# A change to a kernel

A Trainium2 kernel in raw Bass. Each change is traced through the code before it is run; then its result is given, and at the end why.

## The inputs

From the reference program:

~~~python
kernel_name = 'mk_vit_tower_cls_d1_tok_img768_r4_3d304e'
~~~

The reference program's inputs, by name, type and shape:

~~~text
x: float32 [128, 224, 224, 3]
cls_tok: float32 [1, 1, 192]
L0_tok_W: float32 [3840, 192]
L0_tok_b: float32 [192]
L0_attn_Wq: float32 [192, 192]
L0_attn_Wk: float32 [192, 192]
L0_attn_Wv: float32 [192, 192]
L0_attn_Wo: float32 [192, 192]
L0_attn_anchor_w: float32 [6, 32, 6]
L0_attn_anchors: float32 [6, 6]
L0_attn_lam: float32 [6]
L0_ffn_weight_t: int8 [192, 192]
L0_ffn_bias: float32 [192]
~~~

## The kernel

This version passes the check below. Parts that the changes do not touch are left out, as marked.

~~~python
from contextlib import ExitStack
import concourse.bass as bass
from concourse import mybir
F32 = mybir.dt.float32
F32R = mybir.dt.float32r
BF16 = mybir.dt.bfloat16
I8 = mybir.dt.int8
ALU = mybir.AluOpType
ACT = mybir.ActivationFunctionType
AX_X = mybir.AxisListType.X
B, IMG, CH = 128, 224, 3
PT = 16
G = IMG // PT
HR = PT // 2
D = 192
H, HD = 6, 32
HG = H // 2
NTOK = G * G + 1
TP = NTOK + 1
TC = TP // 2
# ... lines 21 to 25 left out
OW = HG * (HD + 1)
# ... lines 27 to 31 left out
SCALE = HD ** -0.5
ACT_INV = 50.0
EFF = 0.02 * 0.01
MAGIC = 12582912.0
GROUPS = 5
INTERIOR, LEFT, RIGHT = range(3)
# ... lines 38 to 43 stand in the diff
    def plus(self, j):
        return At(self.k, self.r + j, self.mod)
    @property
    def fixed(self):
# ... lines 48 to 62 left out
    def within(self, count):
        return not self.fixed or 0 <= self.n < count
    def reuses(self, slots):
        return not self.fixed or self.n >= slots
    def count(self, per, more):
        return self.k * (self.mod * per) + (self.r * per + more)
# ... lines 69 to 72 left out
def vit_block(nc, x, cls_tok, tok_w, tok_b, wq, wk, wv, wo, anchor_w, anchors, lam, ffn_w, ffn_b, out):
    h_dram = nc.dram_tensor("h_scratch", (B, TP, D), F32).ap()
    xn_dram = nc.dram_tensor("xn_scratch", (B, TP, D), F32).ap()
    x_rows = x.rearrange("(g b) (t q r) w c -> t q b g (r w c)", b=32, q=4, r=QR)
    with ExitStack() as ctx:
        def sb(name, shape, dt=F32, where=ctx):
            return where.enter_context(nc.sbuf_tensor(name, shape, dt))
        def sem(name):
            return ctx.enter_context(nc.semaphore(name))
        banks = [ctx.enter_context(nc.psum_tensor(f"bank{i}", [128, 512], F32)) for i in range(6)]
        o_bank = ctx.enter_context(nc.psum_tensor("o_bank", [128, 2, 512], F32))
        ident = sb("ident", [128, 128])
# ... lines 85 to 93 left out
        h_t = sb("h_t", [B, 2, G + 1, D])
        xn_t = sb("xn_t", [B, G + 1, D])
        stats = sb("stats", [B, 2, G + 1, 6])
        ln = sb("ln", [B, 2, 8, G + 1])
# ... lines 98 to 101 left out
def norm_factors(nc, link, st, v, half):
    link(nc.gpsimd.tensor_tensor(v[0], st[:, :, 1], st[:, :, 4], ALU.add))
    link(nc.gpsimd.tensor_tensor(v[1], st[:, :, 1], st[:, :, 4], ALU.subtract))
    link(nc.gpsimd.tensor_tensor(v[2], st[:, :, 2], st[:, :, 5], ALU.add))
    link(nc.gpsimd.tensor_tensor(v[3], v[1], v[1], ALU.mult))
    link(nc.gpsimd.tensor_scalar(v[4], v[2], 1.0 / D, LN_EPS, ALU.mult, ALU.add))
    link(nc.gpsimd.tensor_scalar(v[5], v[3], 0.25, 0.0, ALU.mult, ALU.add))
    link(nc.gpsimd.tensor_tensor(v[4], v[4], v[5], ALU.add))
    link(nc.gpsimd.tensor_tensor(v[6], v[4], half, ALU.pow))
    link(nc.gpsimd.tensor_scalar(v[7], v[0], -0.5, 0.0, ALU.mult, ALU.add))
def build_tokens(nc, s):
    (ctx, tokens, sb, sem, banks, ident, wa_hi, wa_lo, wb, wb_rest, wo_hi, wo_lo, ffn_w_bf, ffn_bias, minus_half,
     h_dram, xn_dram, x_rows) = (
        s[n] for n in ("ctx", "tokens", "sb", "sem", "banks", "ident", "wa_hi", "wa_lo", "wb", "wb_rest", "wo_hi",
# ... lines 116 to 119 left out
    xt = sb("xt", [128, 2, 2, 3, B], F32, tokens)
    tok_bias = sb("tok_bias", [B, D], F32, tokens)
# ... lines 122 to 124 left out
    an_row = sb("an_row", [DB + 1, H, EA], F32, tokens)
    lam_row = sb("lam_row", [DB + 1, H], F32, tokens)
    kb_row = sb("kb_row", [DB + 1, H, HD], F32, tokens)
# ... lines 128 to 135 left out
    bias = slice(DB, DB + 1)
    aw_row = xt[bias].rearrange("p a m c b -> p (a m c b)")[:, 0:H * HD * EA].rearrange("p (h d e) -> p h d e", h=H, d=HD)
    upper, lower = slice(0, 64), slice(64, 128)
# ... lines 139 to 171 left out
    def crop(row, col, p=slice(0, 128)):
        return e_t[p, row, col]
    K_HEADS = ((0, 2), (2, H))
    def head_first(ap, heads):
        return ap[:, heads[0]:heads[1], :].rearrange("p h d -> p d h")
    def dim_first(ap, heads):
        return ap[:, heads[0] * HD:heads[1] * HD].rearrange("p (d h) -> p d h", d=HD)
# ... lines 179 to 183 left out
    def load_half_row(eng, half, quarters, landed):
        cols = slice(half * HALF, half * HALF + HALF)
# ... lines 186 to 200 left out
    def row_kind(t):
        return TOP if t.fixed and t.n == 0 else BOTTOM if t.fixed and t.n == G - 1 else MID
    def opens(t, j):
        return t.fixed and t.n == 0 and j == 0
    LN_PER = 10
    with nc.Block() as block:
        @block.sync
        def _(sp):
            def load(dst, src, landed):
                sp.dma_start(dst, src).then_inc(landed, 16)
# ... lines 211 to 220 left out
            def step(t):
                if t.fixed and t.n == 0:
                    return
                if t.reuses(2):
                    sp.wait_ge(turned, t.count(G, -G))
                load_row(sp, t, (0, 1))
            rows(sp, step)
            sp.wait_ge(biases_landed, 32)
            at_token = (G - 1) * G + 1
            sp.wait_ge(ln_step, G * LN_PER)
            sp.dma_start(xn_dram[:, at_token:at_token + EARLY, :], xn_t[:, 0:EARLY, :]).then_inc(early_stored, 16)
        @block.tensor
        def _(pe):
            def step(t):
                for j in range(G):
# ... lines 236 to 249 left out
                    col = LEFT if j == 0 else RIGHT if j == G - 1 else INTERIOR
                    for c in range(6):
                        last = pe.matmul(token_bank(p)[:, 0:D], xt[:, p, c // 3, c % 3, :],
                                         e_t[:, row_kind(t), col, c // 3, c % 3, :], start=c == 0, stop=c == 5)
                    last.then_inc(embedded, 1)
# ... lines 255 to 300 left out
        def _(dve):
            def add(out, a, b):
                nc.vector.tensor_tensor(out, a, b, ALU.add).then_inc(crops_made, 1)
            def masked_add(out, pair, mask, p):
                nc.vector.scalar_tensor_tensor(out=out[:, :, 1, :], in0=pair[:, :, 1, :], scalar=mask[p, 0:1],
                                               in1=out[:, :, 1, :], op0=ALU.mult, op1=ALU.add).then_inc(crops_made, 1)
# ... lines 307 to 316 left out
            def turn(t, j):
# ... lines 318 to 321 left out
                for c in range(3):
                    last = nc.vector.transpose(xt[:, p, :, c, :].rearrange("p m (g b) -> p g m b", b=32), pix[:, c])
                last.then_inc(turned, 1)
            def token(t, j):
# ... lines 326 to 334 left out
                nc.vector.tensor_tensor(h_t[:, t.slot, j, :], token_bank(j % 2)[:, 0:D], tok_bias[:],
                                        ALU.add).then_inc(h_made, 1)
# ... lines 337 to 341 left out
            for mask, cols in ((m_right, slice(0, HR)), (m_left, slice(HR, PT))):
                nc.vector.tensor_reduce(out=mask[:], in_=diag[:, :, cols], axis=mybir.AxisListType.XY,
                                        op=ALU.add).then_inc(masks_made, 1)
# ... lines 345 to 347 left out
            nc.vector.tensor_tensor(aw_row, aw_row, an_row[bias].unsqueeze(2).broadcast_to([1, H, HD, EA]), ALU.mult)\
                .then_inc(bias_step, 1)
            dve.wait_ge(bias_step, 1)
            nc.vector.tensor_reduce(out=kb_row[bias], in_=aw_row, axis=AX_X, op=ALU.add).then_inc(bias_step, 1)
            dve.wait_ge(bias_step, 2)
            nc.vector.tensor_tensor(kb_row[bias], kb_row[bias], lam_row[bias].unsqueeze(2).broadcast_to([1, H, HD]),
# ... lines 354 to 356 left out
            for heads in K_HEADS:
                nc.vector.tensor_copy(dim_first(wb_rest[bias, K, :], heads), head_first(kb_row[bias], heads))\
                    .then_inc(bias_step, 1)
            dve.wait_ge(bias_step, 5)
            for heads in K_HEADS:
                nc.vector.tensor_tensor(dim_first(wb_rest[BIAS_LO:BIAS_LO + 1, K, :], heads),
                                        head_first(kb_row[bias], heads),
                                        dim_first(wb_rest[bias, K, :], heads).bitcast(F32),
                                        ALU.subtract).then_inc(bias_step, 1)
            everything = slice(0, 128)
            full, left, right = (crop(MID, col) for col in (INTERIOR, LEFT, RIGHT))
            dve.wait_ge(left_landed, 32)
            add(left_pair, w_of[1], w_of[2])
            dve.wait_ge(right_landed, 32)
            add(right_pair, w_of[3], w_of[4])
            dve.wait_ge(whole_landed, 16)
            dve.wait_ge(crops_made, 2)
            add(left, w_of[0], left_pair)
            dve.wait_ge(crops_made, 3)
            add(full, left, right_pair)
# ... lines 377 to 379 left out
            add(right[:, :, 1:3, :], w_of[0][:, :, 1:3, :], right_pair[:, :, 1:3, :])
            dve.wait_ge(crops_made, 6)
            masked_add(right, left_pair, m_right, everything)
            full, left, right = (crop(TOP, col, upper) for col in (INTERIOR, LEFT, RIGHT))
            add(left, w_of[0][upper], w_of[1][upper])
            dve.wait_ge(crops_made, 8)
            add(full, left, w_of[3][upper])
            dve.wait_ge(crops_made, 9)
            masked_add(left, w_of[3][upper], m_left, upper)
            def step(t):
                for j in range(G):
                    if opens(t, j):
                        dve.wait_ge(x_half[0], 256)
                        turn(t, 0)
                        add(right[:, :, 1:3, :], w_of[0][upper, :, 1:3, :], w_of[3][upper, :, 1:3, :])
# ... lines 395 to 398 left out
                    if j + 1 < G:
                        if t.fixed and t.n == 0 and j + 1 == G // 2:
                            dve.wait_ge(x_half[1], 256)
                        turn(t, j + 1)
                    elif not (t.fixed and t.n == G - 1):
                        dve.wait_ge(x_landed[t.plus(1).slot], row_landed(t.plus(1)))
                        turn(t.plus(1), 0)
                    if t.fixed and t.n == 0:
# ... lines 407 to 415 left out
                    else:
                        token(t.plus(-1), G - 1)
                        measure(t.plus(-1), G - 1)
                    if t.fixed and t.n == 1:
# ... lines 420 to 430 left out
                if t.fixed and t.n == G - 1:
# ... lines 432 to 435 left out
        def _(pool):
            pool.memset(ident[:], 0.0).then_inc(zeroed, 1)
            pool.wait_ge(zeroed, 1)
            pool.affine_select(out=ident[:], in_=ident[:], compare_op=ALU.not_equal, fill=1.0, base=0,
                               pattern=[[-1, 128]], channel_multiplier=1).then_inc(ident_made, 1)
            pool.memset(minus_half[:], -0.5).then_inc(ident_made, 1)
            full, left, right = (crop(BOTTOM, col, lower) for col in (INTERIOR, LEFT, RIGHT))
# ... lines 443 to 448 left out
            nc.gpsimd.tensor_tensor(left, w0, w2, ALU.add).then_inc(bottom_made, 1)
            nc.gpsimd.tensor_tensor(right[:, :, 1:3, :], w0[:, :, 1:3, :], w4[:, :, 1:3, :], ALU.add).then_inc(bottom_made, 1)
# ... lines 451 to 454 left out
            nc.gpsimd.tensor_tensor(full, left, w4, ALU.add).then_inc(bottom_made, 1)
            pool.wait_ge(bottom_made, 5)
            for i, side in enumerate((left, right)):
                nc.gpsimd.tensor_tensor(side[:, :, 1, :], side[:, :, 1, :], pairs[lower, i, :, 1, :], ALU.add)\
# ... lines 459 to 461 left out
            pool.dma_start(h_t[:, 0, G, :], s["cls_tok"][0, 0:1, :].broadcast_to([B, D])).then_inc(cls_landed, 16)
            pool.wait_ge(zeros_made, 1)
            pool.dma_start(h_dram[:, NTOK, :], h_t[:, 1, G, :]).then_inc(pads_stored, 16)
            pool.dma_start(xn_dram[:, NTOK, :], h_t[:, 1, G, :]).then_inc(pads_stored, 16)
            def step(t):
                first = t.fixed and t.n == 0
                last = t.fixed and t.n == G - 1
                T = G + 1 if first else EARLY if last else G
                p = t.slot
                pool.wait_ge(stats_made, t.count(G, EARLY if last else G))
                at_token = t.n * G + 1
                if not last:
# ... lines 474 to 476 left out
                at = [0]
                def link(ins):
                    at[0] += 1
                    ins.then_inc(ln_step, 1)
                    pool.wait_ge(ln_step, t.count(LN_PER, at[0]))
                    pool.sem_inc(passed, 1)
                norm_factors(nc, link, st, v, minus_half[:, 0:T])
                if not first:
                    pool.wait_ge(xn_stored, t.count(16, 16))
                    pool.sem_inc(passed, 1)
                for j in range(T):
                    norm = nc.gpsimd.tensor_scalar(xn_t[:, j, :], h_t[:, p, j, :], ln[:, p, 7, j:j + 1],
                                                   ln[:, p, 6, j:j + 1], ALU.add, ALU.mult)
# ... lines 490 to 492 left out
                if first:
                    pool.dma_start(h_dram[:, 0, :], h_t[:, 0, G, :]).then_inc(cls_landed, 16)
                    pool.dma_start(xn_dram[:, 0, :], xn_t[:, G, :]).then_inc(xn_stored, 16)
                if not last:
# ... lines 497 to 499 left out
def build_attention(nc, s):
    (ctx, attention, sb, sem, banks, ident, wa_hi, wa_lo, wb, wb_rest, wo_hi, wo_lo, ffn_w_bf, ffn_bias, minus_half,
     h_dram, xn_dram, out) = (
        s[n] for n in ("ctx", "attention", "sb", "sem", "banks", "ident", "wa_hi", "wa_lo", "wb", "wb_rest", "wo_hi",
                       "wo_lo", "ffn_w_bf", "ffn_bias", "minus_half", "h_dram", "xn_dram", "out"))
    h_t, xn_t, stats, ln, o_bank = (s[n] for n in ("h_t", "xn_t", "stats", "ln", "o_bank"))
    pads_stored, cls_landed, h_stored, xn_stored, early_stored = s["tokens_stored"]
    NS, NP, NX = 2, 3, 3
# ... lines 508 to 517 stand in the diff
    x_hi = tile("x_hi", [DA, NP, 2, 2, TP], F32R)
# ... lines 519 to 532 stand in the diff
    a_lo = tile("a_lo", [DC, NS, 2, TP], F32R)
    h_in = tile("h_in", [TC, NS, 2, D])
    h1 = tile("h1", [TC, NS, 2, D])
    hb = tile("hb", [TC, NS, 2, D])
# ... lines 537 to 539 left out
    qx_t = tile("qx_t", [DC, NS, 2, TP], BF16)
    y = tile("y", [TC, NS, 2, D])
    S_BANK, T_BANK, MISC = banks[0:2], banks[2], banks[3:6]
    def wide(bank, parts):
        return bank[0:parts, 0:2 * TP].rearrange("p (a n) -> p a n", a=2)
    def rows(bank):
        return bank[0:TC, 0:2 * D].rearrange("p (a n) -> p a n", a=2)
    xn_landed = [sem(f"xn_landed{i}") for i in range(MOD)]
    h_landed = [sem(f"h_landed{i}") for i in range(MOD)]
    stacked = [sem(f"stacked{i}") for i in range(NP)]
    max_landed = [sem(f"max_landed{i}") for i in range(MOD)]
# ... lines 551 to 556 stand in the diff
    xt_done, qk_done, vp_done, scored, mt_done = map(sem, ("xt_done", "qk_done", "vp_done", "scored", "mt_done"))
    st_done, av_done, back_done, at_done, op_done, qt_done, ff_done = map(sem, (
        "st_done", "av_done", "back_done", "at_done", "op_done", "qt_done", "ff_done"))
    xhi_done, qkhi_done, v_done, exp_done, mrow_done, ot_done, ahi_done, qxt_done = map(sem, (
        "xhi_done", "qkhi_done", "v_done", "exp_done", "mrow_done", "ot_done", "ahi_done", "qxt_done"))
    xlo_done, qklo_done, max_done, mpart_done, alo_done = map(sem, (
        "xlo_done", "qklo_done", "max_done", "mpart_done", "alo_done"))
# ... lines 564 to 569 stand in the diff
        first, last = 2 * MOD, B - 8
        assert first % MOD == last % MOD == 0
        for i in range(-5, first):
            step(At(0, i, MOD))
        with eng.Fori(first // MOD, last // MOD) as k:
            for r in range(MOD):
                step(At(k, r, MOD))
        for i in range(last, B + 4):
            step(At(0, i, MOD))
    def pair_of(i):
        return i.plus(3 if i.r % 2 else 2)
    with nc.Block() as block:
        @block.sync
        def _(sp):
            def stack(p, dst, row, heads, src):
                sp.dma_start(dst[row * HD:(row + 1) * HD, p.pair, heads[0]:heads[1], :, :].bitcast(F32),
                             src.bitcast(F32)).then_inc(stacked[p.pair], 16)
            def load_xn(n):
                if n.reuses(NX):
                    sp.wait_ge(xt_done, n.count(1, 1 - NX))
                by_chunk = xn_dram[n.n].rearrange("(c p) d -> p c d", p=TC)
                sp.dma_start(xn_in[:, n.slot % NX, :, 0:D], by_chunk).then_inc(xn_landed[n.slot], 16)
                sp.dma_start(xn_in[:, n.slot % NX, :, D:DA + 2 * DB], by_chunk[:, :, DA:D]).then_inc(xn_landed[n.slot], 16)
            def step(i):
                f, p, a, c, k, ahead = i.plus(5), pair_of(i), i.plus(1), i.plus(-1), i.plus(-4), i.plus(7)
                if i.fixed and i.n == -5:
                    load_xn(f)
                    load_xn(f.plus(1))
                if ahead.within(B):
                    load_xn(ahead)
                if p.within(B) and i.r % 2:
                    q_first, q_last, k_first = (0, 4), (4, H), (0, SPLIT)
                    q_rows, k_rows = slice(0, SPLIT * HD), slice(SPLIT * HD, BLOCK)
                    sp.wait_ge(qkhi_done, p.pair_count(3, 1))
                    stack(p, q_st, 0, q_first, qk_hi[:, 0, :])
                    stack(p, q_st, 1, q_first, qk_hi[:, 0, :])
                    sp.wait_ge(qklo_done, p.pair_count(3, 1))
                    stack(p, q_st, 2, q_first, qk_lo[:, 0, :])
                    sp.wait_ge(qkhi_done, p.pair_count(3, 2))
                    stack(p, q_st, 0, q_last, qk_hi[q_rows, 1, :])
                    stack(p, q_st, 1, q_last, qk_hi[q_rows, 1, :])
                    stack(p, k_st, 0, k_first, qk_hi[k_rows, 1, :])
                    stack(p, k_st, 2, k_first, qk_hi[k_rows, 1, :])
                    sp.wait_ge(qklo_done, p.pair_count(3, 2))
                    stack(p, q_st, 2, q_last, qk_lo[q_rows, 1, :])
                    stack(p, k_st, 1, k_first, qk_lo[k_rows, 1, :])
                elif p.within(B):
                    k_last = (SPLIT, H)
                    sp.wait_ge(qkhi_done, p.pair_count(3, 3))
                    stack(p, k_st, 0, k_last, qk_hi[:, 2, :])
                    stack(p, k_st, 2, k_last, qk_hi[:, 2, :])
                    sp.wait_ge(qklo_done, p.pair_count(3, 3))
                    stack(p, k_st, 1, k_last, qk_lo[:, 2, :])
                if k.within(B):
                    sp.wait_ge(y_done, k.count(1, 1))
                    sp.dma_start(out[k.n, 0:TC, :], y[:, k.two, 0, :]).then_inc(y_stored[k.slot], 16)
                    sp.dma_start(out[k.n, TC:NTOK, :], y[0:NTOK - TC, k.two, 1, :]).then_inc(y_stored[k.slot], 16)
                if c.within(B):
                    if c.reuses(NS):
                        sp.wait_ge(h1_done, c.count(1, 1 - NS))
# ... lines 630 to 635 stand in the diff
            sp.dma_start(h_dram[:, (G - 1) * G + 1:NTOK, :], h_t[:, LAST, 0:G, :]).then_inc(last_row_stored, 16)
            sp.wait_ge(last_row_xn, G - EARLY)
            sp.dma_start(xn_dram[:, (G - 1) * G + 1 + EARLY:NTOK, :], xn_t[:, EARLY:G, :]).then_inc(last_row_stored, 16)
            sp.wait_ge(last_row_stored, 32)
            sp.wait_ge(pads_stored, 32)
            sp.wait_ge(cls_landed, 32)
            for p in range(2):
                sp.wait_ge(h_stored[p], 16 * (G // 2 - p))
            sp.wait_ge(xn_stored, 16 * G)
            sp.wait_ge(early_stored, 16)
            images(sp, step)
            for n in range(B - MOD, B):
                sp.wait_ge(y_stored[n % MOD], 32 * (n // MOD + 1))
        @block.tensor
        def _(pe):
            def turn(bank, src, at, width):
                for ic in range(2):
                    for c in range(2):
                        last = pe.transpose(bank[0:width, ic * TP + c * TC:ic * TP + (c + 1) * TC],
                                            src[:, at, c, ic * width:(ic + 1) * width], ident[0:TC, 0:TC])
                return last
# ... lines 657 to 661 left out
            def project_block(bank, p, block):
                cols = slice(block * BLOCK, (block + 1) * BLOCK)
# ... lines 664 to 666 left out
                for i, (weights, inputs) in enumerate(pairs):
                    last = pe.matmul(wide(bank, BLOCK), weights[:, Q:K + 1, :].rearrange("p w n -> p (w n)")[:, cols], inputs,
                                     start=i == 0, stop=i == len(pairs) - 1)
                last.then_inc(qk_done, 1)
            def project_values(bank, n):
                for c in range(2):
                    pairs = products(n, V, slice(0, D), slice(c * TC, (c + 1) * TC))
                    for i, (weights, inputs) in enumerate(pairs):
                        last = pe.matmul(bank[0:TC, c * D:(c + 1) * D], inputs, weights, start=i == 0,
                                         stop=i == len(pairs) - 1)
                return last
            def project_output(bank, n):
                for c in range(2):
                    acc = bank[0:TC, c * D:(c + 1) * D]
                    for ic in range(2):
# ... lines 682 to 685 left out
                        last = pe.matmul(acc, lo, wo_hi[:, ic, :], start=False, stop=ic == 1)
                return last
            def score(n, h):
                if h == 0:
                    pe.wait_ge(stacked[n.pair], n.landed(192))
                if n.reuses(1) or h >= 2:
                    pe.wait_ge(max_done, n.count(H, h - 1))
                for c in range(2):
                    last = pe.matmul(S_BANK[h % 2][0:TC, c * TP:(c + 1) * TP],
                                     q_st[0:ST, n.pair, h, n.two, c * TC:(c + 1) * TC], k_st[0:ST, n.pair, h, n.two, :],
                                     start=True, stop=True)
# ... lines 697 to 702 stand in the diff
                for c in range(2):
                    last = pe.matmul(T_BANK[0:TC, c * TP:(c + 1) * TP],
                                     k_st[:, n.pair, h, n.two, c * TC:(c + 1) * TC], q_st[:, n.pair, h, n.two, :],
# ... lines 706 to 730 stand in the diff
                has_f, has_a, has_b, has_c, has_e, has_g, has_k = (n.within(B) for n in (f, a, b, c, e, g, k))
                p, odd = pair_of(i), i.r % 2 == 1
                has_p = p.within(B)
                if has_a:
                    score(a, 0)
                    score(a, 1)
                if has_p and odd:
# ... lines 738 to 744 stand in the diff
                        pe.wait_ge(qxt_done, k.count(1, 1))
                    elif has_g:
                        pe.wait_ge(h1_done, g.count(1, 1))
                    elif p.plus(-2).within(B):
# ... lines 749 to 751 left out
                elif has_p:
                    if f.plus(-1).within(B):
                        pe.wait_ge(xhi_done, f.count(1, 0))
                        pe.wait_ge(xlo_done, f.count(1, 0))
                    else:
# ... lines 757 to 762 stand in the diff
                    pe.wait_ge(qxt_done, k.count(1, 1))
                    if has_b:
                        pe.wait_ge(v_done, b.count(1, 1))
                    elif k.plus(-1).within(B):
                        pe.wait_ge(y_done, k.count(1, 0))
                    for cc in range(2):
                        for ic in range(2):
                            last = pe.matmul(MISC[1][0:TC, cc * D:(cc + 1) * D],
                                             qx_t[:, k.two, ic, cc * TC:(cc + 1) * TC], ffn_w_bf[:, ic, :],
# ... lines 772 to 779 stand in the diff
                    attend(c)
                if has_b:
                    score_t(b, 0)
                if has_a:
                    score(a, 3)
                if has_e:
                    pe.wait_ge(ahi_done, e.count(1, 1))
                    pe.wait_ge(alo_done, e.count(1, 1))
                    if has_p and (odd or not has_k):
                        pe.wait_ge(qkhi_done, p.pair_count(3, 2))
                        pe.wait_ge(qklo_done, p.pair_count(3, 2))
                    elif has_k:
                        pe.wait_ge(qxt_done, k.count(1, 1))
                    project_output(MISC[0], e).then_inc(op_done, 1)
# ... lines 794 to 799 stand in the diff
                    if has_p:
                        pe.wait_ge(qkhi_done, p.pair_count(3, 1 if odd else 3))
                        pe.wait_ge(qklo_done, p.pair_count(3, 1 if odd else 3))
                    elif f.plus(-1).within(B):
# ... lines 804 to 808 left out
                if has_b:
                    score_t(b, 2)
# ... lines 811 to 817 left out
                if has_c:
                    pe.wait_ge(norm_done, c.count(1, 1))
                    turn(o_bank[:, 0, :], att, c.two, DC).then_inc(at_done, 1)
                if has_a:
                    score(a, 5)
                if has_b:
                    score_t(b, 3)
                if has_a:
                    if has_k:
                        pe.wait_ge(y_done, k.count(1, 1))
                    elif has_b:
                        pe.wait_ge(v_done, b.count(1, 1))
                    project_values(MISC[1], a).then_inc(vp_done, 1)
                if has_b:
                    score_t(b, 4)
                if has_a:
                    pe.wait_ge(mpart_done, a.count(2, 2))
                    if not has_c and has_b:
                        pe.wait_ge(mrow_done, b.count(1, 1))
                    for cc in range(2):
# ... lines 838 to 845 stand in the diff
            def copy(dst, src, done, **affine):
                nc.scalar.activation(dst, src, ACT.Copy, **affine).then_inc(done, 1)
            def exps(n, h):
                act.wait_ge(st_done, n.count(H, h + 1))
                if h == 0 and n.reuses(NS):
                    act.wait_ge(av_done, n.count(1, 1 - NS))
                nc.scalar.activation(probs[:, n.two, h, :, :], wide(T_BANK, TC), ACT.Exp).then_inc(exp_done, 1)
            def high(p, block, bank):
                act.wait_ge(qk_done, p.pair_count(3, block + 1))
                if block == 0 and p.reuses(2):
                    before = p.plus(-2)
                    act.wait_ge(stacked[before.pair], before.landed(192))
                nc.scalar.activation(qk_hi[:, block, :], bank[:, 0:2 * TP], ACT.Copy).then_inc(qkhi_done, 1)
            def step(i):
                f, a, b, c, e, g, k = (i.plus(j) for j in (5, 1, 0, -1, -2, -3, -4))
                has_f, has_a, has_b, has_c, has_e, has_g, has_k = (n.within(B) for n in (f, a, b, c, e, g, k))
                p, odd = pair_of(i), i.r % 2 == 1
# ... lines 863 to 880 stand in the diff
                    exps(b, 2)
                if has_f:
                    act.wait_ge(xt_done, f.count(1, 1))
                    if f.reuses(MOD):
                        act.wait_ge(vp_done, f.count(1, 1 - MOD))
                    copy(x_hi[:, f.pair, f.two, :, :], wide(MISC[2], DA), xhi_done)
                if has_b:
                    exps(b, 3)
                if has_c:
                    act.wait_ge(at_done, c.count(1, 1))
                    if c.reuses(NS):
                        act.wait_ge(op_done, c.count(1, 1 - NS))
                    copy(a_hi[:, c.two, :, :], wide(o_bank[:, 0, :], DC), ahi_done)
                if has_b:
                    exps(b, 4)
                if has_a:
                    act.wait_ge(mt_done, a.count(1, 1))
                    if a.reuses(NS):
                        before = a.plus(-NS)
                        act.wait_ge(max_landed[before.slot], before.landed(16))
                    copy(max_rows[:, a.two, :], o_bank[0:2 * H, 1, 0:TP], mrow_done)
                if has_g:
                    act.wait_ge(qt_done, g.count(1, 1))
                    if g.reuses(NS):
                        act.wait_ge(ff_done, g.count(1, 1 - NS))
                    copy(qx_t[:, g.two, :, :], wide(MISC[0], DC), qxt_done, bias=-MAGIC)
                if has_a:
# ... lines 908 to 915 stand in the diff
            def maxima(n, h):
                dve.wait_ge(scored, n.count(H, h + 1))
                if h == 0 and n.reuses(NS):
# ... lines 919 to 924 stand in the diff
                    before = p.plus(-2)
                    dve.wait_ge(stacked[before.pair], before.landed(192))
                nc.vector.tensor_tensor(qk_lo[:, block, :], bank[:, 0:2 * TP], qk_hi[:, block, :].bitcast(F32),
                                        ALU.subtract).then_inc(qklo_done, 1)
            def step(i):
                f, a, b, c, e, g, k = (i.plus(j) for j in (5, 1, 0, -1, -2, -3, -4))
                has_f, has_a, has_b, has_c, has_e, has_g, has_k = (n.within(B) for n in (f, a, b, c, e, g, k))
                p, odd = pair_of(i), i.r % 2 == 1
                has_p = p.within(B)
# ... lines 934 to 943 stand in the diff
                    low(p, 1, MISC[0])
                if has_k:
                    dve.wait_ge(ff_done, k.count(1, 1))
                    dve.wait_ge(hb_done, k.count(1, 1))
                    if k.reuses(NS):
                        before = k.plus(-NS)
                        dve.wait_ge(y_stored[before.slot], before.landed(32))
                    nc.vector.scalar_tensor_tensor(out=y[:, k.two, :, :], in0=rows(MISC[1]), scalar=EFF,
                                                   in1=hb[:, k.two, :, :], op0=ALU.mult, op1=ALU.add)\
                        .then_inc(y_done, 1)
                if has_g:
                    dve.wait_ge(ln2_step, g.count(LN2_PER, LN2_PER))
                    nc.vector.tensor_scalar(qx[:, g.two, :, :], qx[:, g.two, :, :], ACT_INV, MAGIC, ALU.mult,
                                            ALU.add).then_inc(quant_done, 1)
# ... lines 958 to 962 left out
                if has_e:
                    dve.wait_ge(op_done, e.count(1, 1))
                    dve.wait_ge(h_landed[e.slot], e.landed(16))
                    if e.reuses(NS):
                        dve.wait_ge(hb_done, e.count(1, 1 - NS))
                    nc.vector.tensor_tensor(h1[:, e.two, :, :], rows(MISC[0]), h_in[:, e.two, :, :],
# ... lines 969 to 982 stand in the diff
                    maxima(a, 5)
                    dve.wait_ge(max_done, a.count(H, H))
                    if a.reuses(NS):
                        dve.wait_ge(mt_done, a.count(1, 1 - NS))
                    nc.vector.tensor_copy(max_parts[:, a.two, :, 0:H], neg_max[:, a.two, :, :]).then_inc(mpart_done, 1)
                    dve.wait_ge(mpart_done, a.count(2, 1))
                    nc.vector.tensor_tensor(max_parts[:, a.two, :, H:2 * H], neg_max[:, a.two, :, :],
                                            max_parts[:, a.two, :, 0:H].bitcast(F32),
                                            ALU.subtract).then_inc(mpart_done, 1)
                if has_e:
                    dve.wait_ge(h1_done, e.count(1, 1))
                    for cc in range(2):
                        last = nc.vector.bn_stats(st2[:, e.two, cc, :], h1[:, e.two, cc, :])
                    last.then_inc(st2_done, 1)
                if has_f:
                    dve.wait_ge(xhi_done, f.count(1, 1))
                    if f.reuses(MOD):
                        dve.wait_ge(vp_done, f.count(1, 1 - MOD))
                    for ic, rows_in in enumerate((DA, DB)):
                        last = nc.vector.tensor_tensor(x_lo[0:rows_in, f.pair, f.two, ic, :],
                                                       wide(MISC[2], rows_in)[:, ic, :],
                                                       x_hi[0:rows_in, f.pair, f.two, ic, :].bitcast(F32), ALU.subtract)
                    last.then_inc(xlo_done, 1)
                if has_c:
                    dve.wait_ge(ahi_done, c.count(1, 1))
                    if c.reuses(NS):
# ... lines 1009 to 1017 stand in the diff
                                        ln[:, LAST, 6, j:j + 1], ALU.add, ALU.mult).then_inc(last_row_xn, 1)
            for im in range(2):
                nc.vector.memset(x_lo[DB:BIAS_LO + 1, :, im, 1, :].bitcast(F32), 1.0).then_inc(consts, 1)
            images(dve, step)
# ... lines 1022 to 1035 stand in the diff
                at = [0]
                def link(ins):
                    at[0] += 1
                    ins.then_inc(ln2_step, 1)
                    pool.wait_ge(ln2_step, e.count(LN2_PER, at[0]))
                    pool.sem_inc(passed, 1)
                norm_factors(nc, link, st, v, minus_half[0:TC, 0:2])
                if e.reuses(NS):
                    pool.wait_ge(qt_done, e.count(1, 1 - NS))
                    pool.sem_inc(passed, 1)
# ... lines 1046 to 1051 stand in the diff
                ins.then_inc(last_row_ln, 1)
                pool.wait_ge(last_row_ln, made[0])
# ... lines 1054 to 1060 stand in the diff
_OUTS = [((B, NTOK, D), "float32")]
def kernel(**inputs):
    import numpy as _np
    import concourse.bacc as _bacc
# ... lines 1065 to 1068 left out
    for name in _INS:
        a = _np.ascontiguousarray(inputs[name])
        if name == "L0_tok_W":
            a = a.reshape(4, 2, 2, PT, GROUPS, CH, D).transpose(0, 2, 3, 5, 1, 4, 6).reshape(4, 2, 3, TH, 2, GROUPS, D)
            a = _np.ascontiguousarray(a.transpose(0, 1, 3, 5, 4, 2, 6).reshape(128, GROUPS, 2, 3, D)[:, RAW_ORDER])
        if name in ("L0_attn_Wq", "L0_attn_Wk", "L0_attn_Wv"):
            a = a.T
            if name != "L0_attn_Wv":
                at = 4 if name == "L0_attn_Wq" else 2
                heads = a.reshape(D, H, HD).transpose(0, 2, 1)
# ... lines 1079 to 1084 stand in the diff
        arrays[f"in_{name}_dram"] = a
        args.append(nc.dram_tensor(f"in_{name}_dram", a.shape, _mybir.dt.from_np(a.dtype), kind="ExternalInput").ap())
    for i, (shape, dtype) in enumerate(_OUTS):
        dt = _mybir.dt.from_np(_np.dtype(dtype))
# ... lines 1089 to 1092 left out
~~~

## The check

Each version is built for the chip and then run in the instruction-level simulator with its race detector on. The run must end, and the outputs must be finite and agree with the reference within bounds. A version can fail by a data race, a semaphore race, a deadlock, NaN or inf, wrong values, a read of memory that it has not written, or a refusal by the build. The simulator fills memory that was never written with NaN and refuses most reads of bytes that still belong to an earlier tile. The race detector takes semaphore waits and drains, with what follows from them, as order. Queue order serves between TensorE's matmuls and transposes, except in the row-tile case below; on another engine it does not order a compute instruction's write after an earlier compute instruction's read, whatever the distance. It also counts as data races, when nothing orders them, two engines on one PSUM bank and 32-partition quadrant, reads included; two matmuls from different row tiles of one tiling mode into one bank and quadrant; and two Pool instructions in which different Q7 cores both read or both write the same 16 partitions, the cores being counted from each operand's start partition. A wait on an engine's compute instruction covers its earlier compute instructions. Most reads of SBUF or PSUM bytes last written under another tensor's name are refused, padding included.

## Change 1, to the kernel above

~~~diff
--- before.py
+++ after.py
@@ -38,6 +38,7 @@
 Q, K, V, O = range(4)
 RAW_ORDER = (1, 3, 0, 2, 4)
 EARLY = 8
+HEAD_AT = (0, 1, 4, 2, 3, 5)
 class At:
     def __init__(self, k, r, mod):
         self.k, self.r, self.mod = k, r, mod
@@ -508,10 +509,9 @@
     MOD = 2 * NP
     BLOCK = 4 * HD
     ST = 3 * HD
-    HP = H // 2
+    TILE = 4 * HD
     SPLIT = H - 4
-    TW = 64
-    OR = TW + HD + 1
+    NO_SCORE = -1e30
     def tile(name, shape, dt=F32):
         return sb(name, shape, dt, attention)
     xn_in = tile("xn_in", [TC, NX, 2, DA + 2 * DB])
@@ -519,14 +519,17 @@
     x_lo = tile("x_lo", [DA, NP, 2, 2, TP], F32R)
     qk_hi = tile("qk_hi", [BLOCK, 3, 2 * TP], F32R)
     qk_lo = tile("qk_lo", [BLOCK, 3, 2 * TP], F32R)
-    q_st = tile("q_st", [ST + 2, NP, H, 2, TP], F32R)
-    k_st = tile("k_st", [ST + 2, NP, H, 2, TP], F32R)
-    vals = tile("vals", [TC, NS, 2, H, TW])
+    q_st = tile("q_st", [ST + 3, NP, H, 2, TP], F32R)
+    k_st = tile("k_st", [ST + 3, NP, H, 2, TP], F32R)
+    vals = tile("vals", [TC, NS, 2, H, HD])
+    pick = tile("pick", [TC, HG, HD])
     neg_max = tile("neg_max", [TC, NS, 2, H])
     max_parts = tile("max_parts", [TC, NS, 2, 2 * H], F32R)
     max_rows = tile("max_rows", [2 * H, NS, TP], F32R)
     probs = tile("probs", [TC, NS, H, 2, TP])
-    o_t = tile("o_t", [OR, NS, HP, TP])
+    key_rows = tile("key_rows", [ST + 3, TP])
+    key_sum = tile("key_sum", [TC, NS, H, TP])
+    o_t = tile("o_t", [TILE, NS, 2, TP])
     inv_sum = tile("inv_sum", [TC, NS, 2, H])
     att = tile("att", [TC, NS, 2, D])
     a_hi = tile("a_hi", [DC, NS, 2, TP], F32R)
@@ -551,6 +554,8 @@
     y_stored = [sem(f"y_stored{i}") for i in range(MOD)]
     consts = sem("consts")
     ones_made = sem("ones_made")
+    rows_made = sem("rows_made")
+    no_score_made = sem("no_score_made")
     last_row_ln = sem("last_row_ln")
     last_row_xn = sem("last_row_xn")
     last_row_stored = sem("last_row_stored")
@@ -564,6 +569,7 @@
     sum_done, norm_done, h1_done, st2_done, quant_done, y_done = map(sem, (
         "sum_done", "norm_done", "h1_done", "st2_done", "quant_done", "y_done"))
     ln2_step, hb_done, passed = sem("ln2_step"), sem("hb_done"), sem("passed2")
+    pool_sums, dve_sums = sem("pool_sums"), sem("dve_sums")
     LN2_PER = 11
     LAST = (G - 1) % 2
     def images(eng, step):
@@ -630,6 +636,8 @@
                     sp.dma_start(h_in[:, c.two, :, :], h_dram[c.n].rearrange("(c p) d -> p c d", p=TC))\
                         .then_inc(h_landed[c.slot], 16)
                 if a.within(B):
+                    if a.fixed and a.n == 0:
+                        sp.wait_ge(no_score_made, 1)
                     sp.wait_ge(mrow_done, a.count(1, 1))
                     sp.dma_start(q_st[ST:ST + 2, a.pair, :, a.two, :].bitcast(F32), max_rows[:, a.two, :].bitcast(F32))\
                         .then_inc(max_landed[a.slot], 16)
@@ -697,6 +705,8 @@
                 last.then_inc(scored, 1)
             def score_t(n, h):
                 if h == 0:
+                    if n.fixed and n.n == 0:
+                        pe.wait_ge(ones_made, 1)
                     pe.wait_ge(max_landed[n.slot], n.landed(16))
                 if n.reuses(1) or h >= 1:
                     pe.wait_ge(exp_done, n.count(H, h))
@@ -706,25 +716,36 @@
                                      start=True, stop=True)
                 last.then_inc(st_done, 1)
             def attend(n):
-                pe.wait_ge(exp_done, n.count(H, H))
+                def add_values(at, col, kc):
+                    h = HEAD_AT[at]
+                    kk = TC if kc == 0 else NTOK - TC
+                    pe.matmul(o_bank[at % 4 * HD:(at % 4 + 1) * HD, 0, col:col + TP], vals[0:kk, n.two, kc, h, :],
+                              probs[0:kk, n.two, h, kc, :], start=kc == 0, stop=kc == 1)
+                pe.wait_ge(exp_done, n.count(H, H - 1))
                 pe.wait_ge(v_done, n.count(1, 1))
-                if n.reuses(1):
-                    pe.wait_ge(norm_done, n.count(1, 0))
-                for p in range(HP):
-                    for kc in range(2):
-                        kk = TC if kc == 0 else NTOK - TC
-                        for half in range(2):
-                            h = 2 * p + half
-                            last = pe.matmul(o_bank[half * TW:(half + 1) * TW, p // 2, (p % 2) * TP:(p % 2 + 1) * TP],
-                                             vals[0:kk, n.two, kc, h, :], probs[0:kk, n.two, h, kc, :],
-                                             start=kc == 0, stop=kc == 1)
+                for kc in range(2):
+                    for at in range(4):
+                        add_values(at, 0, kc)
+                for j in range(HG):
+                    if j == 0:
+                        pe.wait_ge(exp_done, n.count(H, H))
+                        pe.wait_ge(pool_sums, n.count(2, 2))
+                    if j < 2:
+                        for at in (4, 5):
+                            add_values(at, TP, j)
+                    else:
+                        pe.wait_ge(dve_sums, n.count(1, 1))
+                    for side in range(2):
+                        to = (2 + side) * HD
+                        last = pe.matmul(o_bank[to:to + HD, 0, TP:2 * TP], pick[:, j, :],
+                                         key_sum[:, n.two, HEAD_AT[side * HG + j], :], start=j == 0, stop=j == HG - 1)
                 last.then_inc(av_done, 1)
             def turn_back(n):
-                pe.wait_ge(ot_done, n.count(2, 2))
+                pe.wait_ge(ot_done, n.count(1, 1))
                 for c in range(2):
-                    for p in range(HP):
-                        last = pe.transpose(o_bank[0:TC, c, 2 * TW * p:2 * TW * p + OR],
-                                            o_t[:, n.two, p, c * TC:(c + 1) * TC], ident[0:OR, 0:OR])
+                    for t in range(2):
+                        last = pe.transpose(o_bank[0:TC, 1, (2 * c + t) * TILE:(2 * c + t + 1) * TILE],
+                                            o_t[:, n.two, t, c * TC:(c + 1) * TC], ident[:, :])
                 last.then_inc(back_done, 1)
             def step(i):
                 f, a, b, c, e, g, k = (i.plus(j) for j in (5, 1, 0, -1, -2, -3, -4))
@@ -738,7 +759,7 @@
                     pe.wait_ge(xhi_done, p.count(1, 2))
                     pe.wait_ge(xlo_done, p.count(1, 2))
                     project_block(MISC[2], p, 0)
-                if has_c:
+                if has_c and (odd or not has_p):
                     score_t(c, 5)
                 if has_p and odd:
                     if has_k:
@@ -757,6 +778,8 @@
                         pe.wait_ge(qkhi_done, p.pair_count(3, 1))
                         pe.wait_ge(qklo_done, p.pair_count(3, 1))
                     project_block(MISC[2], p, 2)
+                    if has_c:
+                        score_t(c, 5)
                 if has_a:
                     score(a, 2)
                 if has_k:
@@ -772,8 +795,6 @@
                                              start=ic == 0, stop=ic == 1)
                     last.then_inc(ff_done, 1)
                 if has_c:
-                    if has_b:
-                        pe.wait_ge(mrow_done, b.count(1, 1))
                     if has_e:
                         pe.wait_ge(ahi_done, e.count(1, 1))
                         pe.wait_ge(alo_done, e.count(1, 1))
@@ -794,6 +815,8 @@
                 if has_b:
                     score_t(b, 1)
                 if has_c:
+                    if has_b:
+                        pe.wait_ge(mrow_done, b.count(1, 1))
                     turn_back(c)
                 if has_f:
                     pe.wait_ge(xn_landed[f.slot], f.landed(32))
@@ -838,8 +861,7 @@
                         last = pe.transpose(o_bank[0:2 * H, 1, cc * TC:(cc + 1) * TC],
                                             max_parts[:, a.two, cc, :].bitcast(F32), ident[0:TC, 0:TC])
                     last.then_inc(mt_done, 1)
-            pe.wait_ge(consts, 4)
-            pe.wait_ge(ones_made, 1)
+            pe.wait_ge(consts, 6)
             images(pe, step)
         @block.scalar
         def _(act):
@@ -863,18 +885,19 @@
                 has_p = p.within(B)
                 if has_p and odd:
                     high(p, 0, MISC[2])
-                if has_c:
+                if has_c and (odd or not has_p):
                     exps(c, 5)
                 if has_p and odd:
                     high(p, 1, MISC[0])
                 elif has_p:
                     high(p, 2, MISC[2])
+                    if has_c:
+                        exps(c, 5)
                 if has_c:
                     act.wait_ge(av_done, c.count(1, 1))
                     if c.reuses(NS):
                         act.wait_ge(back_done, c.count(1, 1 - NS))
-                    copy(o_t[:, c.two, 0:2, :], o_bank[0:OR, 0, 0:2 * TP].rearrange("p (a n) -> p a n", a=2), ot_done)
-                    copy(o_t[:, c.two, 2, :], o_bank[0:OR, 1, 0:TP], ot_done)
+                    copy(o_t[:, c.two, :, :], wide(o_bank[:, 0, :], TILE), ot_done)
                 if has_b:
                     exps(b, 0)
                     exps(b, 1)
@@ -908,8 +931,11 @@
                     act.wait_ge(vp_done, a.count(1, 1))
                     if a.reuses(NS):
                         act.wait_ge(av_done, a.count(1, 1 - NS))
-                    copy(vals[:, a.two, :, :, 0:HD],
+                    copy(vals[:, a.two, :, :, :],
                          MISC[1][0:TC, 0:2 * D].rearrange("p (c h d) -> p c h d", c=2, h=H), v_done)
+            act.wait_ge(rows_made, 2)
+            copy(k_st[ST:ST + 3, :, :, :, :].rearrange("p a h s n -> p (a h s) n"),
+                 key_rows[ST:ST + 3, :].unsqueeze(1).broadcast_to([3, 2 * NP * H, TP]), ones_made)
             images(act, step)
         @block.vector
         def _(dve):
@@ -919,6 +945,12 @@
                     dve.wait_ge(mpart_done, n.count(2, 2 - 2 * NS))
                 nc.vector.tensor_reduce(out=neg_max[:, n.two, :, h], in_=wide(S_BANK[h % 2], TC)[:, :, 0:NTOK],
                                         axis=AX_X, op=ALU.max, negate=True).then_inc(max_done, 1)
+            def add_keys(n):
+                dve.wait_ge(exp_done, n.count(H, H))
+                if n.reuses(NS):
+                    dve.wait_ge(av_done, n.count(1, 1 - NS))
+                nc.vector.tensor_tensor(key_sum[:, n.two, 4:H, :], probs[:, n.two, 4:H, 0, :], probs[:, n.two, 4:H, 1, :],
+                                        ALU.add).then_inc(dve_sums, 1)
             def low(p, block, bank):
                 dve.wait_ge(qkhi_done, p.pair_count(3, block + 1))
                 if block == 0 and p.reuses(2):
@@ -934,10 +966,14 @@
                 if has_a:
                     maxima(a, 0)
                     maxima(a, 1)
+                if has_c and not (has_p and not odd):
+                    add_keys(c)
                 if has_p and odd:
                     low(p, 0, MISC[2])
                 elif has_p:
                     low(p, 2, MISC[2])
+                    if has_c:
+                        add_keys(c)
                 if has_a:
                     maxima(a, 2)
                 if has_p and odd:
@@ -969,14 +1005,15 @@
                                             ALU.add).then_inc(h1_done, 1)
                 if has_c:
                     dve.wait_ge(back_done, c.count(1, 1))
-                    heads = o_bank[0:TC, :, 0:H * TW].rearrange("p c (h w) -> p c h w", w=TW)
+                    heads = o_bank[0:TC, 1, :].rearrange("p (c h w) -> p c h w", c=2, w=HD)
                     inv = inv_sum[:, c.two, :, :]
-                    nc.vector.reciprocal(inv, heads[:, :, :, HD]).then_inc(sum_done, 1)
+                    nc.vector.reciprocal(inv.rearrange("p c (a j) -> p c a j", a=2), heads[:, :, H:H + 2, 0:HG])\
+                        .then_inc(sum_done, 1)
                     dve.wait_ge(sum_done, c.count(1, 1))
                     if c.reuses(NS):
                         dve.wait_ge(at_done, c.count(1, 1 - NS))
                     nc.vector.tensor_tensor(att[:, c.two, :, :].rearrange("p c (h d) -> p c h d", h=H),
-                                            heads[:, :, :, 0:HD], inv.unsqueeze(3).broadcast_to([TC, 2, H, HD]),
+                                            heads[:, :, 0:H, :], inv.unsqueeze(3).broadcast_to([TC, 2, H, HD]),
                                             ALU.mult).then_inc(norm_done, 1)
                 if has_a:
                     maxima(a, 4)
@@ -1009,9 +1046,10 @@
                         dve.wait_ge(op_done, c.count(1, 1 - NS))
                     nc.vector.tensor_tensor(a_lo[:, c.two, :, :], wide(o_bank[:, 0, :], DC),
                                             a_hi[:, c.two, :, :].bitcast(F32), ALU.subtract).then_inc(alo_done, 1)
-            nc.vector.memset(vals[:], 0.0).then_inc(consts, 1)
+            nc.vector.memset(pick[:], 0.0).then_inc(consts, 1)
             dve.wait_ge(consts, 1)
-            nc.vector.memset(vals[:, :, :, :, HD:HD + 1], 1.0).then_inc(consts, 1)
+            for j in range(HG):
+                nc.vector.memset(pick[:, j, j:j + 1], 1.0).then_inc(consts, 1)
             dve.wait_ge(last_row_ln, 9)
             for j in range(EARLY, G):
                 nc.vector.tensor_scalar(xn_t[:, j, :], h_t[:, LAST, j, :], ln[:, LAST, 7, j:j + 1],
@@ -1022,14 +1060,27 @@
         @block.gpsimd
         def _(pool):
             def step(i):
-                e = i.plus(-2)
+                b, e = i, i.plus(-2)
+                def add_keys(first):
+                    pool.wait_ge(exp_done, b.count(H, first + 2))
+                    if first == 0 and b.reuses(NS):
+                        pool.wait_ge(av_done, b.count(1, 1 - NS))
+                    heads = slice(first, first + 2)
+                    nc.gpsimd.tensor_tensor(key_sum[:, b.two, heads, :], probs[:, b.two, heads, 0, :],
+                                            probs[:, b.two, heads, 1, :], ALU.add).then_inc(pool_sums, 1)
+                if b.within(B):
+                    add_keys(0)
                 if not e.within(B):
+                    if b.within(B):
+                        add_keys(2)
                     return
                 pool.wait_ge(h1_done, e.count(1, 1))
                 if e.reuses(NS):
                     pool.wait_ge(y_done, e.count(1, 1 - NS))
                 nc.gpsimd.tensor_tensor(hb[:, e.two, :, :], h1[:, e.two, :, :],
                                         ffn_bias[:].unsqueeze(1).broadcast_to([TC, 2, D]), ALU.add).then_inc(hb_done, 1)
+                if b.within(B):
+                    add_keys(2)
                 pool.wait_ge(st2_done, e.count(1, 1))
                 st = st2[:, e.two, :, :]
                 v = [ln2[:, e.two, j, :] for j in range(9)]
@@ -1046,6 +1097,11 @@
                 for cc in range(2):
                     nc.gpsimd.tensor_scalar(qx[:, e.two, cc, :], h1[:, e.two, cc, :], v[7][:, cc:cc + 1],
                                             v[6][:, cc:cc + 1], ALU.add, ALU.mult).then_inc(ln2_step, 1)
+            pool.memset(key_rows[ST:ST + 3, :], 1.0).then_inc(rows_made, 1)
+            pool.wait_ge(rows_made, 1)
+            pool.affine_select(out=key_rows[ST:ST + 3, 0:NTOK], in_=key_rows[ST:ST + 3, 0:NTOK], compare_op=ALU.is_ge,
+                               fill=0.0, base=1, pattern=[[0, NTOK]], channel_multiplier=-1).then_inc(rows_made, 1)
+            pool.wait_ge(rows_made, 2)
             made = [0]
             def link_last(ins):
                 made[0] += 1
@@ -1054,7 +1110,7 @@
             norm_factors(nc, link_last, stats[:, LAST, EARLY:G, :], [ln[:, LAST, i, EARLY:G] for i in range(8)],
                          minus_half[:, 0:G - EARLY])
             pool.wait_ge(last_row_xn, G - EARLY)
-            pool.memset(k_st[ST:ST + 2, :, :, :, :].bitcast(F32), 1.0).then_inc(ones_made, 1)
+            pool.memset(q_st[ST:ST + 3, :, :, :, :].bitcast(F32), NO_SCORE).then_inc(no_score_made, 1)
             images(pool, step)
 _INS = ["x", "cls_tok", "L0_tok_W", "L0_tok_b", "L0_attn_Wq", "L0_attn_Wk", "L0_attn_Wv", "L0_attn_Wo",
         "L0_attn_anchor_w", "L0_attn_anchors", "L0_attn_lam", "L0_ffn_weight_t", "L0_ffn_bias"]
@@ -1079,6 +1135,7 @@
                 a = _np.concatenate([heads[:, :, :at].reshape(D, -1), heads[:, :, at:].reshape(D, -1)], axis=1)
             a = _np.ascontiguousarray(_np.stack([a[0:DA], _np.concatenate([a[DA:D], a[DA:D]])], axis=1))
         if name == "L0_attn_Wo":
+            a = a.reshape(D, H, HD)[:, HEAD_AT, :].reshape(D, D)
             a = _np.ascontiguousarray(a.T.reshape(2, DC, D).transpose(1, 0, 2))
         if a.dtype == _np.int8:
             a = a.view(_np.int32)
~~~

### Trace

1. Hunks in order.
 - `HEAD_AT` is a position-to-head order.
 - `TILE`=128 and `NO_SCORE` are new. `HP`, `TW`, `OR` go.
 - `q_st`/`k_st` grow to 99 partitions. `vals` loses its ones column.
 - `pick`, `key_rows` and `key_sum` are new. `o_t` becomes [128,2,2,198].
 - New semaphores: `rows_made`, `no_score_made`, `pool_sums`, `dve_sums`.
 - SP waits `no_score_made` at image 0. PE's `ones_made` wait moves into `score_t`.
 - `attend`/`turn_back` get a new layout: bank 0 for sums and values, bank 1 for the turned result.
 - `score_t(c,5)`/`exps(c,5)` move on even steps. The `mrow_done` wait moves to before `turn_back`.
 - `consts` goes 4 to 6. ACT writes the `k_st` tail rows.
 - DVE gets `add_keys`, new `heads` views and `pick` memsets.
 - Pool gets `add_keys`, `key_rows` and the `q_st` memset.
 - The host permutes Wo.

2. Output placement. With H=6, HD=32, TP=198, positions 0..3 (heads 0,1,4,2) go to partitions 32*at, columns 0:198. Positions 4,5 (heads 3,5) go to partitions 0:64, columns 198:396. The sums go to partitions 64:96 and 96:128, columns 198:396. Largest column is 396, inside 512. Every quadrant and column that `wide(o_bank[:, 0, :], TILE)` reads is written, because `pick[:, j, :]` has M=32 and fills its whole quadrant.

3. Do open groups clear each other's bits? On the Trainium skill's PSUM page a starting matmul clears its bank in only the quadrants it writes. Positions 0..3 run kc 0 then 1, one quadrant each, and finish before positions 4,5 start in quadrants 0,1. Clearing bits leaves finished data alone. The sums are one group per quadrant, in 2 and 3. Each j adds into a bit set by j=0. No partial is lost. K is 98 or 99 from partition 0 everywhere, so no second row tile appears; output starts 0/32/64/96 are legal column tiles.

4. Do sums match heads? Row j of side s comes from `HEAD_AT[side * HG + j]`: j=0 heads 0,2; j=1 heads 1,3; j=2 heads 4,5. `pool_sums` 2n+2 covers heads 0..3 before j=0, and `dve_sums` n+1 covers `4:H` before j=2. The first wait, `exp_done` 6n+5, covers heads 0..4, which includes 0,1,4,2. The sixth precedes heads 3 and 5. Right.

5. Turned form. The transpose of 128 x 99 gives 99 x 128 at columns (2c+t)*128, up to 512, exactly bank 1. The view `(c h w)` has h=8: h 0..5 are positions, h 6,7 the sums with w 0..2. The reciprocal's [99,2,2,3] matches `inv` split as a=2, j=3, index 3a+j = position. `att` is thus in position order, and Wo's input columns are taken by `[:, HEAD_AT, :]` before `a.T`. The projection is consistent.

6. Pad key. `key_sum` now includes partition 98 of chunk 1, key 197. Is its probability zero? `affine_select` keeps where 1-p >= 0, so row 2 becomes 0 on columns 0:197, while column 197 keeps 1 in all three rows. ACT copies that to `k_st[96:99]`. `q_st[98]` holds -1e30, so real keys add 0 and the pad key adds -1e30; exp gives 0. This takes p as counted from the operand's first partition; the Trainium skill does not say, and nothing printed contradicts it. The values stay finite. The old 98-row `kk` still guards the value matmuls.

7. First reads. `k_st` tail: Pool memset, `rows_made` 1, select, `rows_made` 2, ACT copy, `ones_made`, PE wait in `score_t(0,0)`. `score` reads only `0:ST`, so it needs none of this. `q_st` tail: Pool memset, then `no_score_made`; SP waits before the first max DMA; PE waits `max_landed`, which carries the memset too. The stack DMAs touch partitions 0..95, disjoint. `pick`: memset, wait 1, three memsets; with two `x_lo` memsets `consts` ends at 6, PE's wait. `vals` is now wholly written by ACT's copy.

8. Pool core conflicts. The `key_rows` operands all start at 96, so the cores agree, and a wait separates them. `key_sum` and `probs` start at 0.

9. WAR on `key_sum`, `probs` and `vals`. Image n writes slot n%2. Pool's `add_keys(0)` and DVE's `add_keys` wait `av_done` n-1, meaning image n-2 is done. Pool's heads 2,3 come after that wait on the same queue. ACT rewrites `probs` after `av_done` n-1; does that cover the Pool and DVE reads of it? PE waited `pool_sums` and `dve_sums` before `av_done`, so yes.

10. Bank 0. `attend(c)` dropped the `norm_done` wait, which protected DVE's read of both banks. Bank 0's last readers are now `a_hi` and `a_lo` of image e; `ahi_done`/`alo_done` waits stay under `has_e`. The `turn` into bank 0 follows `turn_back`, which waited `ot_done`. `ot_done` is now one per image, and the wait is `count(1,1)`.

11. Bank 1. The max transpose of b was written last step and read by ACT's `mrow` copy; `turn_back` now follows `mrow_done` b. DVE's read of the previous image ended at last step's `norm_done` wait on PE. This step's `norm_done` wait precedes `mt`. When `has_c` is false, the `mrow_done` b wait at `mt` still stands. Ordered.

12. Deadlock on an odd middle step i? PE: `project_block(0)`, `score_t(c,5)`, block 1. ACT: high 0, `exps(c,5)`, high 1. DVE: maxima 0,1, `add_keys(c)`, low 0. `score_t(c,5)` needs only `exp_done` of head 4. Even step: PE block 2 then `score_t`; ACT high 2 then exp; DVE low 2 then add. All three conditions agree, also with no p.

13. Pool cycle? `attend(c)` at step i needs Pool's step i-1 `add_keys(2)`, behind `h1_done(i-3)` from DVE at i-1, fed by `op_done` at PE i-1. Its `exp_done` 6b+4 needs `score_t(b,3)` of step i-1, which wants nothing later from Pool. `quant` for g at step i uses ln2 from Pool step i-1. No loop. First trip i=0: e=-2, so both adds run in the early return. At the tail b is out of range and e alone runs.

14. Space: `vals` -3072, `pick` +384, `key_rows` +792, `key_sum` +9504, `o_t` -1584, net +6024 bytes. Attention tiles come to about 156 KB, and shared ones, partly unprinted, are estimated at 50 KB, roughly 207 of 213 KB. This looks to fit, though the total cannot be formed exactly.

15. Operands: DVE's reciprocal and multiply take one PSUM input each; Pool touches only SBUF; the ACT copy covers 3 partitions from 96. DVE's two `probs` inputs start in one quadrant.

16. No fault was found. The riskiest access is the unmasked pad key in `key_sum`, closed by `NO_SCORE` in `q_st[98]` with the select's column limit `0:NTOK`; next is the bank 1 overwrite, closed by `mrow_done` before `turn_back`. Leftover doubt is space and the select's partition origin. The forecast is a pass.

Verdict before the run: it passes the check (chance of passing: 79 in 100).

### Result

The version passed the check. It also gave the right result on a Trainium2 chip.

## Why change 1 passed

A near version failed with a data race:

~~~text
RaceCondition: Serialization hazard (Pool instruction with Q7 core 0 reading SBUF partitions 96-111 then Pool instruction with Q7 core 6 reading SBUF partitions 96-111): the earlier instruction is Pool instruction #366 and engine Pool is only synchronized with Pool instructions through #365 when the current instruction issues; two Q7 cores both reading, or both writing, the same 16 SBUF partitions at the same time can corrupt data and hang the Pool engine (seen on trn2 hardware). Make the Pool engine wait for the earlier instruction's completion before it issues the current one.
Earlier instruction:
[cut]
~~~

From that version to this one:

~~~diff
--- before.py
+++ after.py
@@ -1102,4 +1102,5 @@
             pool.affine_select(out=key_rows[ST:ST + 3, 0:NTOK], in_=key_rows[ST:ST + 3, 0:NTOK], compare_op=ALU.is_ge,
                                fill=0.0, base=1, pattern=[[0, NTOK]], channel_multiplier=-1).then_inc(rows_made, 1)
+            pool.wait_ge(rows_made, 2)
             made = [0]
             def link_last(ins):
~~~

The riskiest place is the new Pool set-up. `pool.affine_select` works on `key_rows[ST:ST + 3, 0:NTOK]`, which starts at partition 96. In a Pool compute instruction the cores are counted from the operand's start partition, so core 0 serves partitions 96 to 98. The next Pool compute instruction is the first in `norm_factors`. It reads `stats[:, LAST, EARLY:G, :]` from partition 0, so core 6 serves 96 to 111.

The buffers differ, so no data dependency orders the pair. The message states the deciding rule: two Q7 cores both reading, or both writing, the same 16 partitions need a completion wait between them. The GPSIMD skill page says that consecutive Pool instructions are no barrier between cores.

`pool.wait_ge(rows_made, 2)` after the select supplies that wait. Without it the run reported core 0 and then core 6 reading 96-111, with Pool synchronized only through #365. The cut message names no operands. That #366 is the select and that the later one is the `norm_factors` add is likely, from the line that differs.

The later `q_st[ST:ST + 3]` memset also starts at 96, ahead of `add_keys` writing `key_sum` from 0. It is ordered through `no_score_made`, `max_landed`, `st_done` and the `exp_done` wait.

The trace in hindsight. The forecast was right. Step 8 is where the deciding hazard belonged. It checked the `key_rows` operands against each other and noted that `key_sum` and `probs` start at 0, but never paired the select with `norm_factors`, nor the `q_st` memset with `add_keys`. The closing `pool.wait_ge(rows_made, 2)` was not named; step 7 gave `rows_made` 2 only as the way to the ACT copy. Steps 6 and 14 left doubts, the select's partition origin and a space total resting on a 50 KB guess for partly unprinted tiles. The pass settles that the kernel fits and that its values are right.

To carry over. When a Pool instruction on a high-start slice is added, compare its start partition with those of the Pool instructions before and after it, even on unrelated buffers, and find the completion wait or an explicit drain between any two in which different cores both read or both write the same 16 partitions.
